# A change to a kernel

A Trainium2 kernel in Tile for eight cores. Each change is traced through the code before it is run; then its result is given, and at the end why.

## The inputs

From the reference program:

~~~python
kernel_name = 'mk_seq_postln_d1_jaxref_r4_aea2b0'
~~~

The reference program's inputs, by name, type and shape, before any split over the cores:

~~~text
L0_attn_x: bfloat16 [8, 512, 256]
L0_attn_w_down_q: bfloat16 [128, 256]
L0_attn_w_down_kv: bfloat16 [128, 256]
L0_attn_w_up_q: bfloat16 [1024, 128]
L0_attn_w_up_k: bfloat16 [1024, 128]
L0_attn_w_up_v: bfloat16 [1024, 128]
L0_attn_w_out: bfloat16 [256, 1024]
L0_attn_ln_scale: bfloat16 [256]
L0_attn_ln_bias: bfloat16 [256]
L0_ffn_w1_w: bfloat16 [1024, 256]
L0_ffn_w1_s: bfloat16 [1024]
L0_ffn_w2_w: bfloat16 [1024, 256]
L0_ffn_w2_s: bfloat16 [1024]
L0_ffn_h1_w: bfloat16 [1024, 1024]
L0_ffn_h1_s: bfloat16 [1024]
L0_ffn_h2_w: bfloat16 [1024, 1024]
L0_ffn_h2_s: bfloat16 [1024]
L0_ffn_w3_w: bfloat16 [256, 1024]
L0_ffn_w3_s: bfloat16 [256]
~~~

## The kernel

This version passes the check below.

~~~python
import numpy as np
import ml_dtypes
from contextlib import ExitStack
from concourse import mybir
BF = mybir.dt.bfloat16
FP16 = mybir.dt.float16
F32 = mybir.dt.float32
AF = mybir.ActivationFunctionType
OP = mybir.AluOpType
AX = mybir.AxisListType
CORES = ("core_a", "core_b", "hbm")
def input_shard_spec():
    return {
        "L0_attn_x": (CORES, None, None),
    }
def _tables():
    bf = ml_dtypes.bfloat16
    ident = np.eye(128, dtype=np.float32)
    sel = np.zeros((128, 128), np.float32)
    sel[0, :] = 1.0
    sel[64, :] = 1.0
    inv = 1.0 / 10000.0 ** (np.arange(0, 64, 2, dtype=np.float32) / 64)
    ang = np.outer(np.arange(512, dtype=np.float32), inv)
    full_c = np.concatenate([np.cos(ang), np.cos(ang)], -1)[:, ::2]
    full_s = np.concatenate([np.sin(ang), np.sin(ang)], -1)[:, ::2]
    freq = (np.arange(128) % 64) // 2
    cos = full_c.T[freq]
    sin = full_s.T[freq] * np.where(np.arange(128) % 2 == 0, -1.0, 1.0)[:, None]
    a = np.concatenate([ident, 2.0 * ident, sel], 1).astype(bf)
    b = np.concatenate([cos, sin], 1).astype(np.float16)
    return a, b
def kernel(tc, ins, outs):
    nc = tc.nc
    out = outs[0]
    x = ins["L0_attn_x"]
    EPS = 1e-5
    tabA, tabB = _tables()
    tA = nc.inline_tensor(tabA, name="tabA")
    tB = nc.inline_tensor(tabB, name="tabB")
    ET = mybir.EngineType
    with ExitStack() as es:
        cst = es.enter_context(tc.sbuf_pool(name="cst", bufs=1))
        wk = es.enter_context(tc.sbuf_pool(name="wk", bufs=2))
        psx = es.enter_context(tc.psum_pool(name="psx", bufs=1))
        psum_stack = ExitStack()
        pse = psum_stack.enter_context(tc.psum_pool(name="pse", bufs=3))
        psv = psum_stack.enter_context(tc.psum_pool(name="psv", bufs=1))
        def etile(dt=F32):
            return pse.tile([128, 2, 512 if dt == F32 else 1024], dt, tag="e", name="e")
        def vtile(n=512, dt=F32):
            return psv.tile([128, n], dt, tag="v", name="v")
        def xtile(n=512, dt=F32):
            return psx.tile([128, n], dt, tag="x", name="x")
        consts = cst.tile([128, 384], BF, name="consts")
        ident, ident2, sel = [consts[:, i * 128:(i + 1) * 128] for i in range(3)]
        ident16 = cst.tile([128, 128], FP16, name="ident16")[:]
        x_sb = cst.tile([128, 4, 256], BF, name="x_sb")
        tab = cst.tile([128, 1024], FP16, name="tab")
        cosT, sinT = tab[:, 0:512], tab[:, 512:1024]
        wd = cst.tile([128, 2, 256], BF, name="wd")
        rowsL = cst.tile([4, 128], BF, name="rowsL")
        rows = cst.tile([32, 128], BF, name="rows")
        wT = {nm: cst.tile([128, 1024], BF, name="wT_" + nm) for nm in "qkv"}
        wTs = cst.tile([128, 2, 256], BF, name="wTs")
        wgO = cst.tile([128, 8, 256], BF, name="wgO")
        wgA = cst.tile([128, 2, 2, 1024], BF, name="wgA")
        wgB = cst.tile([128, 8, 8, 128], BF, name="wgB")
        wgC = cst.tile([128, 8, 8, 128], BF, name="wgC")
        wg3 = cst.tile([128, 8, 256], BF, name="wg3")
        s3 = cst.tile([128, 256], BF, name="s3")
        def row(ap):
            return ap.rearrange("(a b) -> a b", b=128)
        es.enter_context(tc.manual_schedule())
        x_r = x[0].rearrange("(c p) f -> p c f", p=128)
        nc.sync.dma_start(out=x_sb[:, 0:2], in_=x_r[:, 0:2])
        nc.sync.dma_start(out=x_sb[:, 2:4], in_=x_r[:, 2:4])
        nc.scalar.dma_start(out=wd[:, 0, :], in_=ins["L0_attn_w_down_q"][:, :])
        nc.sync.dma_start(out=consts[:], in_=tA[:, :])
        nc.scalar.dma_start(out=wd[:, 1, :], in_=ins["L0_attn_w_down_kv"][:, :])
        nc.gpsimd.dma_start(out=rowsL[0:2, :], in_=row(ins["L0_attn_ln_scale"][:]))
        nc.scalar.dma_start(out=tab[:], in_=tB[:, :])
        nc.gpsimd.dma_start(out=rowsL[2:4, :], in_=row(ins["L0_attn_ln_bias"][:]))
        for nm in "qkv":
            nc.sync.dma_start_transpose(out=wT[nm][:], in_=ins["L0_attn_w_up_" + nm][:, :])
        for i, nm in enumerate(["w1_s", "w2_s", "h1_s", "h2_s"]):
            nc.sync.dma_start(out=rows[8 * i:8 * i + 8, :], in_=row(ins["L0_ffn_" + nm][:]))
        nc.sync.dma_start(out=s3[:], in_=ins["L0_ffn_w3_s"][:].rearrange("(o f) -> o f", o=1).broadcast_to([128, 256]))
        def load_wide(dst, nm):
            for i in range(2):
                yield lambda i=i: nc.sync.dma_start_transpose(
                    out=dst[:, 4 * i:4 * i + 4, :], in_=ins[nm][:, i * 512:(i + 1) * 512])
        def load_rows(dst, nm):
            for i in range(2):
                yield lambda i=i: nc.sync.dma_start_transpose(
                    out=dst[:, :, i * 512:(i + 1) * 512], in_=ins[nm][i * 512:(i + 1) * 512, :])
        def load_blocks(dst, nm):
            for o in range(8):
                yield lambda o=o: nc.sync.dma_start_transpose(
                    out=dst[:, o], in_=ins[nm][o * 128:(o + 1) * 128, :])
        loads = [*load_wide(wgO, "L0_attn_w_out"), *load_rows(wgA[:, 0], "L0_ffn_w1_w"),
                 *load_rows(wgA[:, 1], "L0_ffn_w2_w"), *load_wide(wg3, "L0_ffn_w3_w"),
                 *load_blocks(wgB, "L0_ffn_h1_w"), *load_blocks(wgC, "L0_ffn_h2_w")]
        def load(n):
            for f in loads[:n]:
                f()
            del loads[:n]
        every = [cst.tile([128, 8, n * 256], BF, name=f"every{i}") for i, n in enumerate((2, 1, 1))]
        def gather(dst, src, sem):
            inc = cc.remote_dma_broadcast_einops(dst, src, remote_sem=sem, repeat="R p f -> S p R f")
            cc.wait_inc(sem, inc, acquire=[dst])
        warm = cst.tile([128, 512], BF, name="warm")
        nc.vector.memset(warm[:], 0.0)
        epst = cst.tile([128, 1], F32, name="epst")
        nc.vector.memset(epst[:], EPS)
        scr = cst.tile([128, 1], F32, name="scr")
        nc.scalar.activation(scr[:], epst[:], AF.Sqrt)
        mhalf = cst.tile([128, 4], F32, name="mhalf")
        nc.gpsimd.memset(mhalf[:], -0.5)
        one4 = cst.tile([128, 4], F32, name="one4")
        nc.gpsimd.memset(one4[:], 1.0)
        nc.gpsimd.tensor_tensor(one4[:], one4[:], mhalf[:], op=OP.pow)
        mts = [cst.tile([128, 512], BF, name=f"mt{i}") for i in range(2)]
        for m in mts:
            nc.gpsimd.memset(m[:], 0.0)
        mxp = cst.tile([128, 4, 128], BF, name="mxp")
        nc.vector.memset(mxp[:], 0.0)
        v_sb = cst.tile([128, 4, 16, 65], BF, name="v_sb")
        nc.gpsimd.memset(v_sb[:, :, :, 64:65], 1.0)
        def rstd_of(mv, n, tag):
            t = wk.tile([128, n], F32, tag="ve" + tag, name="ve")
            nc.gpsimd.tensor_scalar(t[:], mv, EPS, None, op0=OP.add)
            r = wk.tile([128, n], F32, tag="rs" + tag, name="rs")
            nc.gpsimd.tensor_tensor(r[:], t[:], mhalf[:, 0:n], op=OP.pow)
            return r
        def rstd_act(mv, n, tag):
            sd = cst.tile([128, n], F32, name="sd" + tag)
            nc.scalar.activation(sd[:], mv, AF.Sqrt, bias=epst[:], scale=1.0)
            return sd
        def rstd_inv(sd, n, tag):
            r = cst.tile([128, n], F32, name="ri" + tag)
            nc.vector.reciprocal(r[:], sd[:])
            return r
        st = cst.tile([128, 4, 6], F32, name="st")
        mv = cst.tile([128, 4, 2], F32, name="mv")
        rs = []
        def x_stats(c):
            nc.vector.bn_stats(st[:, c, :], x_sb[:, c, :])
        def x_aggr(c):
            nc.vector.bn_aggr(mv[:, c, :], st[:, c, :])
        x_stats(0)
        x_stats(1)
        x_aggr(0)
        x_stats(2)
        x_aggr(1)
        rs.append(rstd_act(mv[:, 0:2, 1], 2, "a0"))
        x_stats(3)
        x_aggr(2)
        rs[0] = rstd_inv(rs[0], 2, "a0")
        x_aggr(3)
        rs.append(rstd_act(mv[:, 2:4, 1], 2, "a1"))
        nc.gpsimd.tensor_copy(ident16, ident)
        wps = etile()
        def warm_pe(n):
            for _ in range(n):
                nc.tensor.matmul(wps[:, 0, :], warm[:, 0:128], warm[:], start=True, stop=True)
        warm_pe(8)
        wdT = cst.tile([128, 2, 2, 128], BF, name="wdT")
        scl = cst.tile([128, 4], F32, name="scl")
        pt = vtile(1024, BF)
        for a in range(2):
            for b in range(2):
                o = (a * 2 + b) * 128
                nc.tensor.transpose(pt[:, o:o + 128], wd[:, a, b * 128:(b + 1) * 128], ident)
        nc.tensor.transpose(pt[:, 512:516], rowsL[:], ident[0:4, 0:4])
        nc.scalar.copy(wdT[:].rearrange("p a b f -> p (a b f)"), pt[:, 0:512])
        nc.scalar.copy(scl[:], pt[:, 512:516])
        warm_pe(1)
        xh = cst.tile([128, 4, 256], FP16, name="xh")
        for c in range(4):
            if c == 1:
                rs[1] = rstd_inv(rs[1], 2, "a1")
            nc.vector.tensor_scalar(
                xh[:, c, :], x_sb[:, c, :], mv[:, c, 0:1], rs[c // 2][:, c % 2:c % 2 + 1],
                op0=OP.subtract, op1=OP.mult)
        def up_swap(i):
            src = wT["qk"[i]][:, 0:256].rearrange("p (j e) -> p j e", e=2)
            dst = wTs[:, i, :].rearrange("p (j e) -> p j e", e=2)
            for e in range(2):
                nc.gpsimd.tensor_copy(dst[:, :, 1 - e], src[:, :, e])
        ph = {(0, 0): xtile(256, FP16)[:], (0, 1): etile(FP16)[:, 0, 0:256],
              (1, 0): etile(FP16)[:, 0, 0:256], (1, 1): vtile(256, FP16)[:]}
        hT = [[cst.tile([128, 256], FP16, name=f"hT{t}{d}") for d in range(2)] for t in range(2)]
        cT = [cst.tile([128, 512], FP16, name=f"cT{a}") for a in range(2)]
        for t in range(2):
            for c in range(2):
                for d in range(2):
                    nc.tensor.transpose(ph[t, d][:, c * 128:(c + 1) * 128],
                                        xh[:, 2 * t + c, d * 128:(d + 1) * 128], ident16)
        up_swap(0)
        up_swap(1)
        for t, d in ((0, 0), (0, 1), (1, 1), (1, 0)):
            if t == d:
                nc.scalar.activation(hT[t][d][:], ph[t, d], AF.Identity, scale=scl[:, d:d + 1], bias=scl[:, 2 + d:3 + d])
            else:
                nc.vector.tensor_scalar(hT[t][d][:], ph[t, d], scl[:, d:d + 1], scl[:, 2 + d:3 + d],
                                        op0=OP.mult, op1=OP.add)
        nc.scalar.activation(scr[:], epst[:], AF.Exp)
        pq, pk = [etile()[:, 0, 0:256] for _ in range(2)], vtile()
        halves = [slice(0, 256), slice(256, 512)]
        for a in range(2):
            for t, hf in enumerate(halves):
                for d in range(2):
                    nc.tensor.matmul((pq[t], pk[:, hf])[a], wdT[:, a, d, :], hT[t][d][:], start=d == 0, stop=d == 1)
        for t, hf in enumerate(halves):
            nc.vector.tensor_scalar(cT[0][:, hf], pq[t], 0.125, None, op0=OP.mult)
        nc.vector.tensor_copy(cT[1][:], pk[:])
        qkr = [cst.tile([128, 2, 512], FP16, name=f"r{p}") for p in range(8)]
        cb = cosT.unsqueeze(1).broadcast_to([128, 2, 512])
        sb = sinT.unsqueeze(1).broadcast_to([128, 2, 512])
        AB = {}
        def proj(p, i, ps, swapped=False):
            nm = ("q", "k")[i]
            w = wTs[:, i, p * 128:(p + 1) * 128] if swapped else wT[nm][:, p * 128:(p + 1) * 128]
            nc.tensor.matmul(ps, w, cT[i][:], start=True, stop=True)
        def ab_tiles(p):
            AB[p] = [wk.tile([128, 2, 512], FP16, tag=t, name=t) for t in ("A", "B", "t1", "t2")]
        def stage_P(p, i, ps):
            if i == 0:
                ab_tiles(p)
            A, B = AB[p][0:2]
            proj(p, i, ps)
            nc.scalar.copy(A[:, i, :], ps)
            if i == 1:
                for e in range(2):
                    nc.sync.dma_start(out=B[e:128:2], in_=A[1 - e:128:2])
        def rope_t1(p):
            (nc.vector if p in (1, 2, 3, 5) else nc.gpsimd).tensor_tensor(AB[p][2][:], AB[p][0][:], cb, op=OP.mult)
        def rope_r(p):
            A, B, t1, t2 = AB[p]
            nc.gpsimd.tensor_tensor(t2[:], B[:], sb, op=OP.mult)
            nc.gpsimd.tensor_tensor(qkr[p][:], t1[:], t2[:], op=OP.add)
        load(3)
        ab_tiles(0)
        A, B, t1, t2 = AB[0]
        pAq, pBq, pAk, pBk = etile(), etile(), etile(), vtile()
        proj(0, 0, pAq[:, 0, :])
        proj(0, 0, pBq[:, 0, :], True)
        proj(0, 1, pAk[:, 0, :])
        proj(0, 1, pBk[:], True)
        nc.scalar.copy(A[:, 1, :], pAk[:, 0, :])
        nc.scalar.copy(B[:, 1, :], pBk[:])
        nc.vector.tensor_tensor(t1[:, 0, :], pAq[:, 0, :], cosT, op=OP.mult)
        nc.vector.tensor_tensor(t2[:, 0, :], pBq[:, 0, :], sinT, op=OP.mult)
        nc.vector.tensor_tensor(qkr[0][:, 0, :], t1[:, 0, :], t2[:, 0, :], op=OP.add)
        nc.vector.tensor_tensor(t1[:, 1, :], A[:, 1, :], cosT, op=OP.mult)
        nc.vector.tensor_tensor(t2[:, 1, :], B[:, 1, :], sinT, op=OP.mult)
        nc.vector.tensor_tensor(qkr[0][:, 1, :], t1[:, 1, :], t2[:, 1, :], op=OP.add)
        ab_tiles(1)
        pA, pB = etile(), etile()
        for i in range(2):
            proj(1, i, pA[:, i, :])
        for i in range(2):
            proj(1, i, pB[:, i, :], True)
        nc.scalar.copy(AB[1][0][:].rearrange("p a b -> p (a b)"), pA[:].rearrange("p a b -> p (a b)"))
        nc.scalar.copy(AB[1][1][:].rearrange("p a b -> p (a b)"), pB[:].rearrange("p a b -> p (a b)"))
        DIRECT = (0,)
        LATE = (7,)
        mxs = {}
        def stage_M(p, c):
            r = qkr[p]
            s = etile()
            for h in range(2):
                qs = slice(c * 128, (c + 1) * 128) if p in LATE else slice(c, 512, 4)
                nc.tensor.matmul(s[:, h, :], r[h * 64:(h + 1) * 64, 0, qs],
                                 r[h * 64:(h + 1) * 64, 1, :], start=True, stop=True)
            if p in LATE:
                dst = mxp[:, c, 0:128:64]
            else:
                if c == 0:
                    mxs[p] = wk.tile([128, 2, 4], BF, tag="mx", name="mx")
                dst = mxs[p][:, :, c]
            nc.vector.tensor_reduce(dst, s[:], axis=AX.X, op=OP.max, negate=True)
        def late_MT(p, ps, copy):
            for c in range(4):
                nc.tensor.matmul(ps[:, c * 128:(c + 1) * 128], mxp[:, c, :], ident, start=True, stop=True)
            copy(mts[p % 2][:], ps)
        def stage_MT(p):
            if p in DIRECT or p in LATE:
                return
            for h in range(2):
                nc.sync.dma_start(out=mts[p % 2][64 * h:64 * h + 1, :].rearrange("o (p c) -> o p c", c=4),
                                  in_=mxs[p][:, h, :])
        pTs = {}
        def stage_X(p, c):
            r = qkr[p]
            s = etile()
            for h in range(2):
                nc.tensor.matmul(s[:, h, :], r[h * 64:(h + 1) * 64, 0, c * 128:(c + 1) * 128],
                                 r[h * 64:(h + 1) * 64, 1, :], start=True, stop=True)
            mx = wk.tile([128, 2], F32, tag="mxd", bufs=3, name="mxd")
            nc.vector.tensor_reduce(mx[:], s[:], axis=AX.X, op=OP.max, negate=True)
            if c == 0:
                pTs[p] = wk.tile([128, 2, 4, 512], BF, tag="pT", bufs=3, name="pT")[:]
            def ex():
                pr = wk.tile([128, 2, 512], BF, tag="pr", bufs=4, name="pr")
                for h in range(2):
                    nc.scalar.activation(pr[:, h, :], s[:, h, :], AF.Exp, bias=mx[:, h:h + 1])
                nc.sync.dma_start_transpose(
                    out=pTs[p].rearrange("p h k q -> p (h k) q")[:, :, c * 128:(c + 1) * 128],
                    in_=pr[:].rearrange("p h k -> p (h k)"))
                if c == 3:
                    pTs[p] = pTs[p].rearrange("p h k q -> p k h q")
            return ex
        def stage_E(p, c, defer=False):
            r = qkr[p]
            if c == 0:
                pTs[p] = wk.tile([128, 4, 2, 512], BF, tag="pT", bufs=3, name="pT")[:]
            pT = pTs[p]
            ss = etile()
            for h in range(2):
                nc.tensor.matmul(ss[:, h, :], r[h * 64:(h + 1) * 64, 1, c * 128:(c + 1) * 128],
                                 r[h * 64:(h + 1) * 64, 0, :], start=True, stop=False)
            for h in range(2):
                nc.tensor.matmul(ss[:, h, :], sel[h * 64:(h + 1) * 64, :],
                                 mts[p % 2][h * 64:(h + 1) * 64, :], start=False, stop=True)
            def ex():
                nc.scalar.activation(pT[:, c], ss[:], AF.Exp)
            if defer:
                return ex
            ex()
        at = cst.tile([128, 8, 4, 128], BF, name="at")
        atT = cst.tile([128, 8, 512], BF, name="atT")
        avs = {}
        def stage_V(p, i):
            h, half = i // 2, i % 2
            hh = 2 * p + h
            if half == 0:
                avs[hh] = (xtile if h and p < 6 else vtile)()
            av = avs[hh][:, 0:260].rearrange("p (c f) -> p c f", c=4)
            for c in (2 * half, 2 * half + 1):
                for k in range(4):
                    nc.tensor.matmul(av[:, c, :], pTs[p][:, k, h, c * 128:(c + 1) * 128],
                                     v_sb[:, k, hh, :], start=k == 0, stop=k == 3)
        def stage_N(p, h):
            av = avs[2 * p + h][:, 0:260].rearrange("p (c f) -> p c f", c=4)
            rc = wk.tile([128, 4, 1], F32, tag="rc", bufs=3, name="rc")
            nc.vector.reciprocal(rc[:], av[:, :, 64:65])
            return lambda: nc.vector.tensor_tensor(at[:, p, :, h * 64:(h + 1) * 64], av[:, :, 0:64],
                                                   rc[:].broadcast_to([128, 4, 64]), op=OP.mult)
        def stage_AT(p):
            nc.sync.dma_start_transpose(out=atT[:, p, :].rearrange("p (c t) -> p c t", c=4),
                                        in_=at[:, p].rearrange("p c f -> p (c f)"))
        sclF = cst.tile([128, 32], F32, name="sclF")
        def share_rows():
            p = ftile(64, BF, tag="s")
            nc.tensor.transpose(p[:, 0:32], rows[:], ident[0:32, 0:32])
            nc.scalar.copy(sclF[:], p[:, 0:32])
        def v_proj(c):
            for hf in range(2):
                p = (xtile if hf else vtile)()
                nc.tensor.matmul(p[:], cT[1][:, c * 128:(c + 1) * 128], wT["v"][:, hf * 512:(hf + 1) * 512],
                                 start=True, stop=True)
                nc.scalar.copy(v_sb[:, c, hf * 8:(hf + 1) * 8, 0:64], p[:].rearrange("p (h f) -> p h f", h=8))
        stage_P(2, 0, xtile()[:])
        stage_P(2, 1, vtile()[:])
        rope_t1(1)
        rope_r(1)
        x0 = [stage_X(0, c) for c in range(3)]
        x0[0]()
        stage_P(3, 0, xtile()[:])
        stage_P(3, 1, vtile()[:])
        x0.append(stage_X(0, 3))
        for f in x0[1:]:
            f()
        rope_t1(2)
        rope_r(2)
        v_proj(0)
        stage_M(1, 0)
        stage_M(1, 1)
        stage_M(1, 2)
        v_proj(1)
        stage_M(1, 3)
        stage_MT(1)
        rope_t1(3)
        rope_r(3)
        stage_M(2, 0)
        stage_P(4, 0, vtile()[:])
        stage_P(4, 1, xtile()[:])
        rope_t1(4)
        rope_r(4)
        stage_M(2, 1)
        v_proj(2)
        v_proj(3)
        stage_M(2, 2)
        def P(p, i, tile):
            return lambda: stage_P(p, i, tile()[:])
        def rope(p):
            rope_t1(p)
            rope_r(p)
        def AT(p):
            return lambda: stage_AT(p)
        misc = {
            (1, 0): P(5, 0, xtile), (1, 1): P(5, 1, xtile), (1, 3): P(6, 0, vtile),
            (2, 1): P(6, 1, xtile), (2, 3): P(7, 0, vtile), (3, 1): P(7, 1, xtile),
        }
        t1s = {(1, 2): 5, (2, 2): 6, (3, 2): 7}
        yo, rs2 = {}, {}
        def out_proj(c, js):
            if 0 in js:
                if c < 2:
                    yo[c] = (xtile(256) if c == 0 else ftile(tag="f"))[:]
                    nc.tensor.matmul(yo[c], ident2, x_sb[:, c, :], start=True, stop=False)
                elif c == 2:
                    both = psy.tile([128, 512], F32, name="yo23")[:]
                    nc.tensor.matmul(both, ident2, x_sb[:, 2:4, :].rearrange("p c f -> p (c f)"),
                                     start=True, stop=False)
                    yo[2], yo[3] = both[:, 0:256], both[:, 256:512]
            for j in js:
                nc.tensor.matmul(yo[c], atT[:, j, c * 128:(c + 1) * 128], wgO[:, j, :],
                                 start=False, stop=j == 7 and c != 2)
        seq = [(p, c) for p in range(8) for c in range(4)]
        norm = []
        for p in range(1, 6):
            for i in range(4):
                s = 4 * p + i
                stage_E(p, i)
                if s + 7 < len(seq):
                    stage_M(*seq[s + 7])
                while norm:
                    norm.pop()()
                if i == 0 and p < 7:
                    stage_MT(p + 1)
                if i == 0 and p > 1:
                    stage_AT(p - 2)
                if i in (2, 3):
                    load(1)
                if (p, i) in t1s:
                    rope(t1s[(p, i)])
                stage_V(p - 1, i)
                if i % 2 == 1:
                    norm.append(stage_N(p - 1, i // 2))
                f = misc.get((p, i))
                if f:
                    f()
        def E(s):
            stage_E(*seq[s])
        def M(s):
            stage_M(*seq[s])
        def V(p, i):
            stage_V(p, i)
            if i % 2 == 1:
                norm.append(stage_N(p, i // 2))
        def flush():
            while norm:
                norm.pop()()
        E(24)
        M(31)
        flush()
        stage_AT(4)
        V(5, 0)
        E(25)
        V(5, 1)
        flush()
        late_MT(7, etile()[:, 0, :], nc.vector.tensor_copy)
        E(26)
        V(5, 2)
        E(27)
        V(5, 3)
        E(28)
        flush()
        stage_AT(5)
        E(29)
        V(6, 0)
        V(6, 1)
        flush()
        E(30)
        E(31)
        V(6, 2)
        V(6, 3)
        flush()
        load(32)
        nc.gpsimd.tensor_tensor(wg3[:], wg3[:], s3[:].unsqueeze(1).broadcast_to([128, 8, 256]), op=OP.mult)
        out_proj(0, range(5))
        psum_stack.close()
        psf = es.enter_context(tc.psum_pool(name="psf", bufs=3))
        psy = es.enter_context(tc.psum_pool(name="psy", bufs=1))
        pss = es.enter_context(tc.psum_pool(name="pss", bufs=3))
        turn = [0]
        def ftile(n=256, dt=F32, tag=None):
            if tag is None:
                tag = "fsfsfsx"[turn[0] % 7]
                turn[0] += 1
            if tag == "x":
                return xtile(n, dt)
            return (psf if tag == "f" else pss).tile([128, n], dt, tag=tag, name=tag)
        cc = es.enter_context(tc.collective(
            replica_groups=[list(range(8))],
            shared_outs=[e[:] for e in every], sems=6))
        x1 = cst.tile([128, 4, 256], BF, name="x1")
        x1T = cst.tile([128, 2, 512], BF, name="x1T")
        mv2 = cst.tile([128, 4, 2], F32, name="mv2")
        rc7 = cst.tile([128, 4, 2, 1], F32, name="rc7")
        pVs = {}
        def tail_N(c):
            pVh = pVs[c][:].rearrange("p (h f) -> p h f", h=2)
            nc.vector.reciprocal(rc7[:, c], pVh[:, :, 64:65])
            nc.vector.tensor_tensor(at[:, 7, c, :].rearrange("p (h f) -> p h f", h=2),
                                    pVh[:, :, 0:64], rc7[:, c].broadcast_to([128, 2, 64]), op=OP.mult)
        def tail_V(c, defer=False):
            pV = pVs[c] = ftile(130, tag="s")
            for h in range(2):
                for k in range(4):
                    nc.tensor.matmul(pV[:, h * 65:(h + 1) * 65], pTs[7][:, k, h, c * 128:(c + 1) * 128],
                                     v_sb[:, k, 14 + h, :], start=k == 0, stop=k == 3)
            if not defer:
                tail_N(c)
        def tail_T(c, eng):
            pa = ftile(128, BF, tag="s")
            nc.tensor.transpose(pa[:], at[:, 7, c, :], ident)
            eng(atT[:, 7, c * 128:(c + 1) * 128], pa[:])
        def ln_stats(c):
            s = wk.tile([128, 6], F32, tag="st2", name="st2")
            nc.vector.bn_stats(s[:], yo[c])
            nc.vector.bn_aggr(mv2[:, c, :], s[:])
        def ln_apply(c):
            nc.vector.tensor_scalar(x1[:, c, :], yo[c], mv2[:, c, 0:1], rs2[c // 2][:, c % 2:c % 2 + 1],
                                    op0=OP.subtract, op1=OP.mult)
        def x1_T(c, eng):
            px = ftile(256, BF, tag="s")
            for d in range(2):
                nc.tensor.transpose(px[:, d * 128:(d + 1) * 128], x1[:, c, d * 128:(d + 1) * 128], ident)
            eng(x1T[:, :, c * 128:(c + 1) * 128], px[:].rearrange("p (d f) -> p d f", d=2))
        tail_V(0)
        pa = ftile(512, BF, tag="s")
        for c in range(4):
            nc.tensor.transpose(pa[:, c * 128:(c + 1) * 128], at[:, 6, c, :], ident)
        nc.scalar.copy(atT[:, 6, :], pa[:])
        tail_V(1)
        out_proj(1, range(2))
        tail_T(0, nc.vector.tensor_copy)
        out_proj(1, range(2, 4))
        tail_T(1, nc.vector.tensor_copy)
        out_proj(0, [5, 6, 7])
        nc.scalar.activation(scr[:], epst[:], AF.Sqrt)
        share_rows()
        ln_stats(0)
        out_proj(1, range(4, 8))
        ln_stats(1)
        sd2 = rstd_act(mv2[:, 0:2, 1], 2, "b")
        nc.scalar.activation(scr[:], epst[:], AF.Silu)
        tail_V(2)
        rs2[0] = rstd_inv(sd2, 2, "b")
        ln_apply(0)
        ln_apply(1)
        tail_V(3, defer=True)
        out_proj(2, range(7))
        out_proj(3, range(2))
        x1_T(0, nc.vector.tensor_copy)
        tail_N(3)
        out_proj(3, range(2, 4))
        x1_T(1, nc.vector.tensor_copy)
        tail_T(2, nc.vector.tensor_copy)
        out_proj(3, range(4, 7))
        s1v, s2v, h1v, h2v = [sclF[:, 8 * i:8 * i + 8] for i in range(4)]
        G = wk.tile([128, 8, 512], BF, tag="pT", bufs=3, name="G")
        H1 = wk.tile([128, 8, 512], BF, tag="pT", bufs=3, name="H1")
        H2 = G
        mv3 = cst.tile([128, 4, 2], F32, name="mv3")
        y = cst.tile([128, 4, 256], BF, name="y")
        def hs(t):
            return slice(t * 256, t * 256 + 256)
        def ffn_G(t, o):
            pp = [ftile(), ftile()]
            for j in range(2):
                for d in range(2):
                    nc.tensor.matmul(pp[j][:], wgA[:, j, d, o * 128:(o + 1) * 128],
                                     x1T[:, d, hs(t)], start=d == 0, stop=d == 1)
            sa = wk.tile([128, 256], BF, tag="sa", name="sa")
            nc.scalar.activation(sa[:], pp[0][:], AF.Silu, scale=s1v[:, o:o + 1])
            nc.vector.scalar_tensor_tensor(G[:, o, hs(t)], pp[1][:], s2v[:, o:o + 1], sa[:],
                                           op0=OP.mult, op1=OP.mult)
        def ffn_H(a, b, src, dst, wg, sv):
            n = b - a
            def mm(pp, o, ks):
                for k in ks:
                    nc.tensor.matmul(pp[:, 0:n], wg[:, o, k, :], src[:, k, a:b],
                                     start=k == 0, stop=k == 7)
            def ev(pp, o):
                nc.scalar.activation(dst[:, o, a:b], pp[:, 0:n], AF.Gelu, scale=sv[:, o:o + 1])
            pps = [ftile() for _ in range(4)]
            for o in range(4):
                mm(pps[o], o, range(7))
            for o in range(4):
                mm(pps[o], o, [7])
                ev(pps[o], o)
            for o in range(4, 8):
                pp = ftile()
                mm(pp, o, range(8))
                ev(pp, o)
        yps, rs3 = {}, {}
        def ffn_w3(c):
            yp = ftile()[:]
            if c == 3:
                nc.tensor.matmul(yp, ident, x1[:, c, :], start=True, stop=False)
            for k in range(8):
                nc.tensor.matmul(yp, H2[:, k, c * 128:(c + 1) * 128], wg3[:, k, :],
                                 start=c < 3 and k == 0, stop=k == 7)
            yps[c] = yp
        def fin_res(c):
            z = wk.tile([128, 256], F32, tag="z", bufs=3, name="z")
            nc.vector.tensor_tensor(z[:], yps[c], x1[:, c, :], op=OP.add)
            yps[c] = z[:]
        def fin_stats(c, act=False):
            s = wk.tile([128, 6], F32, tag="st2", name="st2")
            nc.vector.bn_stats(s[:], yps[c])
            nc.vector.bn_aggr(mv3[:, c, :], s[:])
            if act:
                rs3[c] = rstd_inv(rstd_act(mv3[:, c, 1:2], 1, "t"), 1, "t")
            else:
                rs3[c] = rstd_of(mv3[:, c, 1:2], 1, "c")
        def fin_y(c):
            nc.vector.tensor_scalar(y[:, c, :], yps[c], mv3[:, c, 0:1], rs3[c][:], op0=OP.subtract, op1=OP.mult)
        def fin_out(i, c0, n):
            gather(every[i][:], y[:, c0:c0 + n, :].rearrange("p c f -> p (c f)"), cc.sems[i])
            for c in range(n):
                nc.sync.dma_start(out=out[:, (c0 + c) * 128:(c0 + c + 1) * 128, :].rearrange("r p f -> p r f"),
                                  in_=every[i][:, :, c * 256:(c + 1) * 256])
        ffn_G(0, 0)
        tail_T(3, nc.vector.tensor_copy)
        ffn_G(0, 1)
        out_proj(2, [7])
        ffn_G(0, 2)
        out_proj(3, [7])
        for o in range(3, 8):
            ffn_G(0, o)
        ln_stats(2)
        ln_stats(3)
        rs2[1] = rstd_of(mv2[:, 2:4, 1], 2, "b")
        ln_apply(2)
        ln_apply(3)
        ffn_H(0, 256, G, H1, wgB, h1v)
        x1_T(2, nc.vector.tensor_copy)
        x1_T(3, nc.vector.tensor_copy)
        ffn_H(0, 256, H1, H2, wgC, h2v)
        ffn_G(1, 0)
        ffn_G(1, 1)
        ffn_G(1, 2)
        ffn_w3(0)
        for o in range(3, 8):
            ffn_G(1, o)
            if o == 5:
                fin_res(0)
        fin_stats(0)
        ffn_w3(1)
        fin_res(1)
        fin_stats(1)
        fin_y(0)
        fin_y(1)
        fin_out(0, 0, 2)
        ffn_H(256, 384, G, H1, wgB, h1v)
        ffn_H(256, 384, H1, H2, wgC, h2v)
        ffn_w3(2)
        fin_res(2)
        fin_stats(2)
        fin_y(2)
        fin_out(1, 2, 1)
        ffn_H(384, 512, G, H1, wgB, h1v)
        ffn_H(384, 512, H1, H2, wgC, h2v)
        nc.scalar.activation(scr[:], epst[:], AF.Sqrt)
        ffn_w3(3)
        fin_stats(3, act=True)
        fin_y(3)
        last = [slice(i * 32, (i + 1) * 32) for i in range(4)]
        incs = [cc.remote_dma_broadcast_einops(every[2][q], y[q, 3, :], remote_sem=cc.sems[2 + i],
                                               repeat="R p f -> S p R f") for i, q in enumerate(last)]
        for i, q in enumerate(last):
            cc.wait_inc(cc.sems[2 + i], incs[i], acquire=[every[2][q]])
            (nc.sync, nc.scalar, nc.sync, nc.sync)[i].dma_start(
                out=out[:, 384 + q.start:384 + q.stop, :].rearrange("r p f -> p r f"), in_=every[2][q])
~~~

## The check

Each version is built for the chip and then run in the instruction-level simulator with its race detector on. The run must end, and the outputs must be finite and agree with the reference within bounds. A version can fail by a data race, a semaphore race, a deadlock, NaN or inf, wrong values, a read of memory that it has not written, or a refusal by the build. The simulator fills memory that was never written with NaN and refuses most reads of bytes that still belong to an earlier tile. Tile gives a tile its slot at its first write; tiles of one tag take their slots in the order in which the code first writes them, while other ready work may be reordered; a deadlock over slots is found when the kernel is built. The race detector takes semaphore waits and drains, with what follows from them, as order. Queue order serves between TensorE's matmuls and transposes, except in the row-tile case below; on another engine it does not order a compute instruction's write after an earlier compute instruction's read, whatever the distance. It also counts as data races, when nothing orders them, two engines on one PSUM bank and 32-partition quadrant, reads included; two matmuls from different row tiles of one tiling mode into one bank and quadrant; and two Pool instructions in which different Q7 cores both read or both write the same 16 partitions, the cores being counted from each operand's start partition. A wait on an engine's compute instruction covers its earlier compute instructions. Most reads of SBUF or PSUM bytes last written under another tensor's name are refused, padding included.

## Change 1, to the kernel above

~~~diff
--- before.py
+++ after.py
@@ -345,8 +345,12 @@
             av = avs[2 * p + h][:, 0:260].rearrange("p (c f) -> p c f", c=4)
             rc = wk.tile([128, 4, 1], F32, tag="rc", bufs=3, name="rc")
             nc.vector.reciprocal(rc[:], av[:, :, 64:65])
-            return lambda: nc.vector.tensor_tensor(at[:, p, :, h * 64:(h + 1) * 64], av[:, :, 0:64],
-                                                   rc[:].broadcast_to([128, 4, 64]), op=OP.mult)
+            dst = at[:, p, :, h * 64:(h + 1) * 64]
+            if h and p in (2, 3):
+                def on_act(c):
+                    nc.scalar.activation(dst[:, c, :], av[:, c, 0:64], AF.Identity, scale=rc[:, c, :])
+                return [lambda: (on_act(0), on_act(1)), lambda: (on_act(2), on_act(3))]
+            return [lambda: nc.vector.tensor_tensor(dst, av[:, :, 0:64], rc[:].broadcast_to([128, 4, 64]), op=OP.mult)]
         def stage_AT(p):
             nc.sync.dma_start_transpose(out=atT[:, p, :].rearrange("p (c t) -> p c t", c=4),
                                         in_=at[:, p].rearrange("p c f -> p (c f)"))
@@ -426,11 +430,11 @@
                 stage_E(p, i)
                 if s + 7 < len(seq):
                     stage_M(*seq[s + 7])
-                while norm:
-                    norm.pop()()
+                if norm:
+                    norm.pop(0)()
                 if i == 0 and p < 7:
                     stage_MT(p + 1)
-                if i == 0 and p > 1:
+                if i == 1 and p > 1:
                     stage_AT(p - 2)
                 if i in (2, 3):
                     load(1)
@@ -438,7 +442,7 @@
                     rope(t1s[(p, i)])
                 stage_V(p - 1, i)
                 if i % 2 == 1:
-                    norm.append(stage_N(p - 1, i // 2))
+                    norm.extend(stage_N(p - 1, i // 2))
                 f = misc.get((p, i))
                 if f:
                     f()
@@ -449,10 +453,10 @@
         def V(p, i):
             stage_V(p, i)
             if i % 2 == 1:
-                norm.append(stage_N(p, i // 2))
+                norm.extend(stage_N(p, i // 2))
         def flush():
             while norm:
-                norm.pop()()
+                norm.pop(0)()
         E(24)
         M(31)
         flush()
~~~

### Trace

1. The hunks in order.
 - Hunk 1: `stage_N` returns a list. For `h and p in (2, 3)` it holds two lambdas, each issuing two ScalarE `AF.Identity` activations from `av` (PSUM) times `rc[:, c, :]` into `dst`. Otherwise it holds one VectorE multiply as before. It touches `at`, the tag "x" bank and the tag "rc".
 - Hunk 2: the loop pops one closure per trip from the front, and `stage_AT(p - 2)` moves from `i == 0` to `i == 1`.
 - Hunk 3: `append` becomes `extend` in the loop.
 - Hunk 4: the same in `V`, and `flush` pops from the front.

2. Shapes and legality of the new instructions. `dst = at[:, p, :, h * 64:(h + 1) * 64]` is [128, 4, 64] and `dst[:, c, :]` is [128, 64] bf16 in SBUF. `av[:, c, 0:64]` is [128, 64] fp32 in PSUM, starting at element 65c of the bank, so at byte 260c, a multiple of 4. `rc` is [128, 4, 1] F32, so `rc[:, c, :]` is [128, 1], one scale per partition. The Trainium skill's ScalarE page gives out = func(scale*in + bias), with scale allowed as a [128,1] pointer operand, and its PSUM page lets ScalarE read PSUM. A pointer scale with the default bias appears in `AF.Silu, scale=s1v[:, o:o + 1]`, and `AF.Identity` in the `hT` code. The operands are of forms that the kernel already builds.

3. Are the values equal? The VectorE form computed av[:, c, 0:64] times rc broadcast along 64 columns. For each c the ScalarE form computes identity(rc[:, c] * av[:, c, 0:64]) + 0. The two lambdas cover c = 0, 1 and c = 2, 3, which is all four. `on_act` closes over `dst`, `av` and `rc`, locals of that one `stage_N` call, so no later call rebinds them. Each c is a literal argument, not a loop variable. The same numbers result, apart from rounding.

4. Does every closure run, in time for `stage_AT`? Trips by hand follow.
 - (1,1): `stage_V(0,1)`, then the list gets N(0,0). (1,2) pops it. (1,3) adds N(0,1). (2,0) pops it, and (2,1) issues `stage_AT(0)`. Both halves of `at[:, 0]` are traced before.
 - (2,1) adds N(1,0), popped at (2,2). (2,3) adds N(1,1), popped at (3,0). `stage_AT(1)` is at (3,1).
 - (3,1) adds N(2,0), popped at (3,2). (3,3) extends by two for N(2,1). (4,0) pops the c = 0, 1 half; (4,1) pops the c = 2, 3 half, and the following lines of the same trip issue `stage_AT(2)`.
 - (4,1), later in the trip: `stage_V(3,1)` and N(3,0), popped at (4,2). (4,3) extends by two for N(3,1); (5,0) and (5,1) pop them, then `stage_AT(3)`.
 - (5,1) adds N(4,0), popped at (5,2). (5,3) adds N(4,1), one closure.
 - After the loop: `E(24)`, `M(31)`, `flush()` runs N(4,1), then `stage_AT(4)`.
 In (4,1) and (5,1) the pop stands above `if i == 1 and p > 1: stage_AT(p - 2)`, so the transpose is traced after all writers of its source. Moving it to `i == 1` is what makes that true for p = 2 and 3.

5. Is a transpose lost or doubled? The loop gives 0, 1, 2, 3 for p = 2..5; the tail issues 4 and 5; 6 and 7 go through TensorE into `atT`. `out_proj(0, range(5))` reads `atT` 0..4, all traced earlier. Nothing is missing.

6. Can the x bank be overwritten before ScalarE has read it? `avs[hh] = (xtile if h and p < 6 else vtile)()` with bufs=1. The h = 1 tile for p = 2 is first written at (3,2) by `stage_V(2,2)`. `misc` users of xtile: (1,0), (1,1), (2,1), (3,1); the last precedes (3,2). The next x tile is first written at (4,2) by `stage_V(3,2)`. The last ScalarE read is traced at (4,1), one trip earlier, and the release of the slot includes it. For p = 3: first write (4,2), last read (5,1), next first write (5,2) by `stage_V(4,2)`. For p = 1 the VectorE read at (3,0) comes before P(7,1) takes xtile at (3,1). The second half lands one trip before trip 2, whose `stage_V` takes the slot next.

7. The v bank: N(p-1, 0) is popped at (p,2) in every trip above, and the `vtile` requests of `misc` are at (1,3) and (2,3). In (4,1) the old pair is used up before N(3,0) enters, so N(3,0) still leaves at (4,2), ahead of `stage_V(4,0)` at (5,0). The queue never slips by a trip.

8. PSUM collisions on x: the VectorE reciprocal reads column 64 of each group in the same bank that ScalarE reads. ScalarE also reads `rc`, which that reciprocal writes, so Tile's dependency puts ScalarE after it. TensorE finished `stage_V(p,3)` before the reciprocal. The next TensorE writer waits for the slot release, which depends on all accessors, ScalarE included. No two engines meet unordered there.

9. The `rc` tag has bufs=3. First writes: N(2,0) at (3,1), N(2,1) at (3,3), N(3,0) at (4,1), N(3,1) at (4,3), N(4,0) at (5,1). N(4,0) reuses the slot of N(2,1), whose last reader was traced at (4,1). N(4,1) at (5,3) reuses N(3,0)'s, last read at (4,2). N(5,0) reuses that of N(3,1), last read at (5,1). Every reader precedes the reusing write.

10. Could the longer ScalarE queue close a cycle? At (4,1) ScalarE runs exp for `stage_E(4,1)`, then the two activations. The exp needs TensorE's `ss`, which needs `mts[0]` from `stage_MT(4)`, on SP at (3,0). The activations need only `rc` and `av`, complete at (3,3). SP's `stage_AT(2)` waits for these; behind it on SP are `load(1)` and `stage_MT(5+)`. `stage_MT(5)` stands at (4,0), ahead of `stage_AT(2)`. TensorE at (4,2) waits for ScalarE work of (4,1), whose own inputs are earlier TensorE instructions and, for `rc`, VectorE's earlier reciprocal. Every wait points to earlier trips or earlier lines of the same trip, so no cycle forms. On SP in (3,1), `stage_AT(1)` precedes P(7,1)'s copies and waits on VectorE work of (3,0).

11. Writers of `at[:, 2]`: VectorE columns 0..63, ScalarE columns 64..127, disjoint bytes, and the transpose depends on both by Tile's tracking. All DMA transposes stay on the SP queue, so no second transposing stream arises; `tc.collective` is opened only after the last of them in the code.

12. Activation tables: the ScalarE page says that cheap functions such as identity appear in every set as filler, and that the compiler back end places loads where needed. `Exp` around these calls is unaffected.

13. Weighing up: no fault was found. The riskiest new access is ScalarE's read of the x bank at (4,1) and (5,1), closed by `norm.pop(0)()` standing above `stage_V(p - 1, i)`, with the next xtile first written only at `i == 2`. The forecast is a pass.

Verdict before the run: it passes the check (chance of passing: 95 in 100).

### Result

The version passed the check.

## Why change 1 passed

A near version read memory that it had not written, or went out of bounds:

~~~text
concourse.bass_interp.WorkerFailure: Worker process crashed during simulation: 1 (exit code 1), 2 (exit code 1), 3 (exit code 1), 4 (exit code 1), 5 (exit code 1), 6 (exit code 1), 7 (exit code 1), 8 (exit code 1)
Worker 1 raised RuntimeError: Attempt to read data for sbuf tensor at_294 (id: 66) accessed memory that's partially uninitialized
(The other workers' errors are in this exception's `raised`, and on stderr.)
~~~

From that version to this one:

~~~diff
--- before.py
+++ after.py
@@ -435,5 +435,5 @@
                 if i == 0 and p < 7:
                     stage_MT(p + 1)
-                if i == 0 and p > 1:
+                if i == 1 and p > 1:
                     stage_AT(p - 2)
                 if i in (2, 3):
~~~

The place most easily broken is the order of trace between the writers of `at[:, 2]` and `at[:, 3]` and the transpose that reads them. Change 1 splits the second-head normalisation for p = 2 and 3 into two closures and lets `norm.pop(0)()` run only one per trip. N(2,1) enters the list at (3,3). (4,0) writes c = 0 and 1 of columns 64 to 127; (4,1) writes c = 2 and 3. `if i == 1 and p > 1:` stands below the pop, so `stage_AT(2)` is traced at (4,1) after both writes. p = 3 follows the same pattern at (5,0) and (5,1).

The near version has the same split but `if i == 0 and p > 1:`. There `stage_AT(2)` at (4,0) reads all of `at[:, 2]` with one 64-column half of c = 2 and 3 not yet written. That fits its message, "sbuf tensor at_294 ... partially uninitialized". The message names no instruction; `stage_AT(2)` is likely the reader, being the first transpose traced too early. The deciding rule is Tile's own: it takes dependencies from the order in which accesses are traced, so a later-traced write cannot feed an earlier-traced read. In the kernel before the change, `while norm:` emptied the list first, so `i == 0` was late enough.

On a chip. No chip run of this version is shown, and a pass in the simulator leaves that open.

The trace in hindsight. Step 4 decided it: its hand run puts the second half's pop at (4,1) and (5,1), above `stage_AT`, and says that moving the transpose to `i == 1` "is what makes that true for p = 2 and 3", which the near version's failure bears out.

Step 10 has one false phrase: "behind it on SP are `load(1)` and `stage_MT(5+)`". `stage_MT(5)` is issued at (4,0), ahead of `stage_AT(2)`; the first one behind is `stage_MT(6)` at (5,0). The step's next sentence gives the right place for `stage_MT(5)`, and its finding stands.

The pass settles the doubts over the x bank, the `rc` slots and a cycle for the simulator's run. No step rested on left-out lines.

To carry over. When deferred writes are split into more closures and drained one per trip, recount the trip in which the last piece is issued, and check that every reader of the whole buffer is traced after it.
